# A change to a kernel

A Trainium2 kernel in raw Bass. Each change is traced through the code before it is run; then its result is given, and at the end why.

## The inputs

From the reference program:

~~~python
kernel_name = 'mk_decoder_preln_d1_seqx_r8_4970b2'
~~~

The reference program's inputs, by name, type and shape:

~~~text
x: float32 [4, 256, 256]
ctx_1024: float32 [4, 256, 128]
L0_attn_Wq: float32 [2048, 256]
L0_attn_Wk: float32 [512, 256]
L0_attn_Wv: float32 [512, 256]
L0_attn_Wo: float32 [256, 2048]
L0_xattn_in_proj_w: float32 [256, 128]
L0_xattn_conv_w: float32 [256, 4]
L0_xattn_conv_b: float32 [256]
L0_xattn_x_proj_w: float32 [40, 256]
L0_xattn_dt_proj_w: float32 [256, 8]
L0_xattn_dt_proj_b: float32 [256]
L0_xattn_A_log: float32 [256, 16]
L0_xattn_D: float32 [256]
L0_ffn_wq_gate: int32 [704, 256]
L0_ffn_s_gate: float32 [704]
L0_ffn_wq_up: int32 [704, 256]
L0_ffn_s_up: float32 [704]
L0_ffn_wq_down: int32 [256, 704]
L0_ffn_s_down: float32 [256]
~~~

## The kernel

This version passes the check below. Parts that the changes do not touch are left out, as marked.

~~~python
from contextlib import ExitStack
import numpy as np
import concourse.bass as bass
from concourse import mybir
F32 = mybir.dt.float32
BF16 = mybir.dt.bfloat16
I32 = mybir.dt.int32
ALU = mybir.AluOpType
ACT = mybir.ActivationFunctionType
AX = mybir.AxisListType
P = 128
B, S, HID = 4, 256, 256
H, KVH, HD = 32, 8, 64
GRP = H // KVH
TB = S // P
KT = HID // P
UNITS = B * KVH
ROT = (GRP + 1) * HD
QKC = ROT + HD
GC = (GRP + 2) * HD
NS = 16
DM = 128
DI = 256
EB = DI // P
DC = 4
DR = 8
XR = DR + 2 * NS
L = B * S
HF = 704
HT = -(-HF // P)
HP = [min(P, HF - P * i) for i in range(HT)]
EPS = 1e-5
ZERO_POINT = 128.0
MASKED = -3.0e38
LAG = 4
LAST_SCANS = [1, 2, 2, 2, 2, 2, 1, 0]
NPAR = DC + 3 + NS
def decoder_layer(nc, x, ctx_t, wqkv_t, wo_t, cos_t, sin_t, inproj_t, ssm_par, xproj_t, dtproj_t,
                  wgate_t, wup_t, wdown_t, s_gate, s_up, s_down, bc_scratch, out):
    ctx = ExitStack()
    with ctx:
        def sb(name, shape, dt=F32):
            return ctx.enter_context(nc.sbuf_tensor(name, shape, dt))
        def sem(name):
            return ctx.enter_context(nc.semaphore(name))
        wqkv = sb("wqkv", [P, KT, KVH, GC])
        wo = sb("wo", [P, H // 2, HID])
        wgu_i = sb("wgu_i", [P, 2, KT, HF], I32)
        wgu = wgu_i[:].bitcast(F32)
        wdn_i = sb("wdn_i", [P, HT, HID], I32)
        wdn = wdn_i[:].bitcast(F32)
        sgu = sb("sgu", [P, 2, HT])
        sdn = sb("sdn", [P, HID])
        cos_s = sb("cos_s", [P, TB, ROT])
        sin_s = sb("sin_s", [P, TB, ROT])
# ... lines 56 to 100 left out
        xdbl = attn_t[:].rearrange("p a s -> p (a s)")[0:XR, 3 * L:4 * L]
        flat_n = qkn[:].rearrange("p r t n -> p (r t n)")
        flat_t = qkt[:].rearrange("p r k s -> p (r k s)")
        sz = flat_n[:, 0:TB * HID].rearrange("p (t n) -> p t n", t=TB)
        gz = flat_n[:, TB * HID:2 * TB * HID].rearrange("p (t n) -> p t n", t=TB)
        xh2 = flat_t[:, 0:TB * HID].rearrange("p (t n) -> p t n", t=TB)
        xh2_t = flat_t[:, TB * HID:2 * TB * HID].rearrange("p (k n) -> p k n", k=KT)
        gate = ropec[:].rearrange("p t n -> p (t n)")[:, 0:2 * S].rearrange("p (r s) -> p r s", r=2)
        hid_t = prob1[:].rearrange("p a b s -> p (a b s)")[:, 0:HT * S].rearrange(
            "p (h s) -> p h s", h=HT)
        ps_s = ctx.enter_context(nc.psum_tensor("ps_s", [P, 3, 512], F32))
        ps_r = ctx.enter_context(nc.psum_tensor("ps_r", [P, 2, 512], F32))
        ps_p = ctx.enter_context(nc.psum_tensor("ps_p", [P, 2, 512], F32))
        ps_o = ctx.enter_context(nc.psum_tensor("ps_o", [P, 512], F32))
        x_in, ssm_in, wqkv_in, tab_in, wo_in, ffn_in = (
            sem(n) for n in ("x_in", "ssm_in", "wqkv_in", "tab_in", "wo_in", "ffn_in"))
        wqkv_in2, ctx_in, par_in = sem("wqkv_in2"), sem("ctx_in"), sem("par_in")
        bc_out, bc_in0, bc_in1, out_done = (sem(n) for n in ("bc_out", "bc_in0", "bc_in1", "out_done"))
        bc_in = [bc_in0, bc_in1]
        consts = sem("consts")
        ln_stat, ln_rstd, ln_x = sem("ln_stat"), sem("ln_rstd"), sem("ln_x")
        xt_ps, xt_sb, xt_ready = sem("xt_ps"), sem("xt_sb"), sem("xt_ready")
        v_chain, p_chain = sem("v_chain"), sem("p_chain")
# ... lines 124 to 135 left out
        wo_done = sem("wo_done")
# ... lines 137 to 156 left out
        gt_ps, x2_done, st2_done, r2_done = sem("gt_ps"), sem("x2_done"), sem("st2_done"), sem("r2_done")
        xh2_done, x2t_ps, x2t_sb = sem("xh2_done"), sem("x2t_ps"), sem("x2t_sb")
        bn2_done = sem("bn2_done")
        gu_ps, gate_done, hid_done = sem("gu_ps"), sem("gate_done"), sem("hid_done")
        dn_ps, res_done = sem("dn_ps"), sem("res_done")
        wq_done = sem("wq_done")
        LAST = B - 1
        def scans(b, g):
            if g < 0:
                return [(b, g - LAG)]
            if isinstance(b, int) and b == LAST:
                at = sum(LAST_SCANS[:g]) - LAG
                return [(b, at + i) for i in range(LAST_SCANS[g])]
            return [(b, g - LAG)] if not isinstance(b, int) or b * KVH + g >= LAG else []
# ... lines 171 to 173 left out
        def _(sp):
            sp.dma_start(xs[:], x.rearrange("(t p) n -> p t n", p=P)).then_inc(x_in, 16)
            sp.dma_start(xproj[:], xproj_t.rearrange("(e p) n -> p e n", p=P)).then_inc(ssm_in, 16)
            sp.dma_start(dtproj[:], dtproj_t).then_inc(ssm_in, 16)
            w = wqkv_t.rearrange("(k p) g n -> p k g n", p=P)
            sp.dma_start(wqkv[:, :, 0:2, :], w[:, :, 0:2, :]).then_inc(wqkv_in, 16)
            sp.dma_start(cos_s[:], cos_t.rearrange("(t p) n -> p t n", p=P)).then_inc(tab_in, 16)
            sp.dma_start(sin_s[:], sin_t.rearrange("(t p) n -> p t n", p=P)).then_inc(tab_in, 16)
            sp.dma_start(wqkv[:, :, 2:KVH, :], w[:, :, 2:KVH, :]).then_inc(wqkv_in2, 16)
            sp.wait_ge(xdbl_sb, 2)
            sp.dma_start(bc_scratch, xdbl[DR:XR, :]).then_inc(bc_out, 16)
            sp.wait_ge(bc_out, 16)
            def load_bc(n):
                for c in range(2):
                    sp.dma_start(bc[:, n, c, :], bc_scratch[c * NS + n:c * NS + n + 1, :].to_broadcast([P, L])
                                 ).then_inc(bc_in[n], 16)
            load_bc(0)
            sp.dma_start(wo[:], wo_t.rearrange("(k p) n -> p k n", p=P)).then_inc(wo_in, 16)
            for i, w in enumerate((wgate_t, wup_t)):
                sp.dma_start(wgu_i[:, i, :, :], w.rearrange("(k p) n -> p k n", p=P)).then_inc(ffn_in, 16)
            full = P * (HT - 1)
            sp.dma_start(wdn_i[:, 0:HT - 1, :], wdown_t[0:full, :].rearrange("(k p) n -> p k n", p=P)
                         ).then_inc(ffn_in, 16)
            sp.dma_start(wdn_i[0:HP[-1], HT - 1, :], wdown_t[full:HF, :]).then_inc(ffn_in, 16)
            for i, s in enumerate((s_gate, s_up)):
                with nc.allow_non_contiguous_dma(reason="704 scales, once"):
                    sp.dma_start(sgu[:, i, 0:HT - 1], s[0:full].rearrange("(k p) -> p k", p=P)
                                 ).then_inc(ffn_in, 16)
                    sp.dma_start(sgu[0:HP[-1], i, HT - 1:HT], s[full:HF].rearrange("(p k) -> p k", k=1)
                                 ).then_inc(ffn_in, 16)
            sp.dma_start(sdn[:], s_down.rearrange("(a n) -> a n", a=1).to_broadcast([P, HID])
                         ).then_inc(ffn_in, 16)
            sp.wait_ge(ssm_ready, 5)
            load_bc(1)
            with sp.Fori(0, NS // 2 - 1) as j:
                for k in range(2):
                    sp.wait_ge(hc_done, j * 4 + 2 * k + 2)
                    for c in range(2):
                        sp.dma_start(bc[:, k, c, :],
                                     bc_scratch[bass.ds(j * 2 + (c * NS + k + 2), 1), :].to_broadcast([P, L])
                                     ).then_inc(bc_in[k], 16)
            with sp.Fori(0, B) as b:
                sp.wait_ge(res_done, b + 1)
                sp.dma_start(out[bass.ds(b, 1), :, :].rearrange("b (t p) n -> p (b t) n", p=P),
                             x1[:, bass.ds(b * TB, TB), :]).then_inc(out_done, 16)
            sp.wait_ge(out_done, 16 * B)
        @block.gpsimd
        def _(pool):
# ... lines 222 to 227 left out
            nc.gpsimd.memset(conv_in[:, :, :, 0:DC - 1], 0.0).then_inc(consts, 1)
            pool.wait_ge(consts, 6)
            for m in (ident, ident_b):
                nc.gpsimd.affine_select(out=m[:], in_=m[:], compare_op=ALU.not_equal, fill=1.0, base=0,
                                        pattern=[[-1, P]], channel_multiplier=1).then_inc(consts, 1)
            m0 = mask_diag[:].rearrange("p (h k) -> p h k", h=GRP)
            nc.gpsimd.affine_select(out=m0, in_=m0, compare_op=ALU.is_ge, fill=MASKED, base=0,
                                    pattern=[[0, GRP], [-1, P]], channel_multiplier=1).then_inc(consts, 1)
            pool.wait_ge(ln_stat, B * TB)
            nc.gpsimd.tensor_scalar(rstd[:], mv[:, :, 1], EPS, 1.0, ALU.add, ALU.mult).then_inc(p_chain, 1)
            pool.wait_ge(p_chain, 1)
            nc.gpsimd.tensor_tensor(rstd[:], rstd[:], half[:], ALU.pow).then_inc(ln_rstd, 1)
            by_batch = lambda v: v.rearrange("p (b s) -> p b s", b=B)
            acc, tap = by_batch(du[:, 1, :]), by_batch(y[:, 1, :])
            pool.wait_ge(par_in, 16)
            pool.wait_ge(inp_sb, 2 * EB)
            nc.gpsimd.tensor_scalar(acc, conv_in[:, 1, :, 0:S], par[:, 1, 0:1], par[:, 1, DC:DC + 1],
                                    ALU.mult, ALU.add).then_inc(conv_done1, 1)
            for j in range(1, DC):
                if j > 1:
                    pool.wait_ge(conv_done1, 2 * j - 1)
                nc.gpsimd.tensor_scalar(tap, conv_in[:, 1, :, j:j + S], par[:, 1, j:j + 1], 1.0,
                                        ALU.mult, ALU.mult).then_inc(conv_done1, 1)
                pool.wait_ge(conv_done1, 2 * j)
                nc.gpsimd.tensor_tensor(acc, acc, tap, ALU.add).then_inc(conv_done1, 1)
            nc.gpsimd.memset(rsum[:], 0.0).then_inc(state_free, 1)
            nc.gpsimd.memset(rinv[:], 0.0).then_inc(state_free, 1)
            def add_rope(b, g):
                u = mulof(b, KVH) + g
                for t in range(TB):
                    pool.wait_ge(rope_mul, u * 4 + 2 * (t + 1))
                    if t == 0 and not (isinstance(b, int) and 8 * b + g < 2):
                        pool.wait_ge(qkt_done, u * 2 - 2)
                    o = qkn[:, g % 2, t, :]
                    nc.gpsimd.tensor_tensor(o[:, 0:ROT], ropec[:, t, :], ropes[:, t, :], ALU.add
                                            ).then_inc(rope_add, 1)
                    nc.gpsimd.tensor_tensor(o[:, ROT:QKC], ropec[:, t, ROT - HD:], ropes[:, t, ROT - HD:],
                                            ALU.add).then_inc(rope_add, 1)
            def normalise(b, g):
                u = mulof(b, KVH) + g
                pool.wait_ge(consts, 9)
                pool.wait_ge(rinv_done, u + 1)
                for h in range(GRP):
                    nc.gpsimd.tensor_scalar(prob0[:, g % 2, h, :], prob0[:, g % 2, h, :],
                                            rinv[:, g % 2, h:h + 1], 1.0, ALU.mult, ALU.mult
                                            ).then_inc(norm_done, 1)
                for h in range(GRP):
                    nc.gpsimd.tensor_scalar(prob1[:, g % 2, h, :], prob1[:, g % 2, h, :],
                                            rinv[:, g % 2, GRP + h:GRP + h + 1], 1.0, ALU.mult, ALU.mult
                                            ).then_inc(norm_done, 1)
            def add_y(b, g):
                u = mulof(b, KVH) + g
                pool.wait_ge(hc_done, u + 1)
                pool.wait_ge(state_free, u + 1)
                nc.gpsimd.tensor_tensor(y[:, g % 2, :], y[:, g % 2, :], state[:, g % 2, :], ALU.add
                                        ).then_inc(state_free, 1)
            add_rope(0, 0)
            add_rope(0, 1)
            normalise(0, 0)
            def x1_rstd(lo, hi, step):
                r = rstd1[:, lo * TB:hi * TB]
                pool.wait_ge(st1_done, hi * TB)
                nc.gpsimd.tensor_scalar(r, mv1[:, lo * TB:hi * TB, 1], EPS, 1.0, ALU.add, ALU.mult
                                        ).then_inc(p_chain, 1)
                pool.wait_ge(p_chain, step)
                nc.gpsimd.tensor_tensor(r, r, half[:, lo * TB:hi * TB], ALU.pow).then_inc(r1_done, 1)
            def batch(b, first, last):
                for g in range(KVH):
                    if not (last and g + 2 >= KVH):
                        add_rope(b, g + 2)
                    if not (first and g == 0):
                        for v in scans(b, g - 1):
                            add_y(*v)
                    if not (last and g + 1 >= KVH):
                        normalise(b, g + 1)
                    if last and g == 2:
                        x1_rstd(0, LAST, 2)
            batch(0, True, False)
            with pool.Fori(1, LAST) as b:
                batch(b, False, False)
            batch(LAST, False, True)
            def ffn_rstd(b):
                pool.wait_ge(st2_done, mulof(b, TB) + TB)
                nc.gpsimd.tensor_tensor(rstd2[:], mv2[:, :, 1], eps[:], ALU.add).then_inc(p_chain, 1)
                pool.wait_ge(p_chain, b + (4 if not isinstance(b, int) else 3))
                nc.gpsimd.tensor_tensor(rstd2[:], rstd2[:], half[:, 0:TB], ALU.pow).then_inc(r2_done, 1)
            ffn_rstd(0)
            x1_rstd(LAST, B, 4)
            with pool.Fori(1, B) as b:
                ffn_rstd(b)
        @block.scalar
        def _(act):
            def copy_qkt(b, g):
                u = mulof(b, KVH) + g
                slot = g - 2
                for t in range(TB):
                    act.wait_ge(qkt_done, u * 2 + t + 1)
                    bank = (5 * slot + 3 + t) % 2
                    nc.scalar.activation(qkt[:, g % 2, :, t * P:(t + 1) * P],
                                         ps_r[:, bank, 0:3 * P].rearrange("p (k s) -> p k s", k=3), ACT.Copy
                                         ).then_inc(qkt_copied, 1)
            def exps(b, g, part):
                u = mulof(b, KVH) + g
                act.wait_ge(nmax_done, u * 3 + 3 - part)
                r = g % 2
                for k in range(GRP if part == 0 else 2):
# ... lines 334 to 340 left out
            def copy_pt(b, g, fill):
                u = mulof(b, KVH) + g
                act.wait_ge(pt_done, u * 3 + fill + 1)
                nc.scalar.activation(pt[:, fill, :], ps_r[:, (5 * g + fill) % 2, :], ACT.Copy
                                     ).then_inc(pt_act, 1)
            def copy_attn(b, g):
                u = mulof(b, KVH) + g
                act.wait_ge(pv_done, u + 1)
                if g == 0 and not (isinstance(b, int) and b == 0):
                    act.wait_ge(wo_done, b + 1)
                nc.scalar.activation(attn_t[:, 2 * g:2 * g + 2, :],
                                     ps_o[:].rearrange("p (k s) -> p k s", k=2), ACT.Copy
                                     ).then_inc(attn_copied, 1)
            def decays(b, g):
                u = mulof(b, KVH) + g
                n = b * (KVH // 2) + g // 2
                act.wait_ge(decay_free, u + 1)
                nc.scalar.activation(
                    decay[:, g % 2, :].rearrange("p (b s) -> p b s", b=B)[:, :, 1:],
                    delta[:, g % 2, :].rearrange("p (b s) -> p b s", b=B)[:, :, 1:],
                    ACT.Exp, scale=a_neg[:, g % 2, bass.ds(n, 1)]).then_inc(decay_done, 1)
# ... lines 362 to 365 left out
            act.sem_inc(attn_copied, 1)
            act.wait_ge(consts, 6)
            for i in range(2 * EB):
                e, h = divmod(i, 2)
# ... lines 370 to 390 left out
            def prepare_scan(g):
                for e in range(EB):
                    if g == 0:
                        act.wait_ge(dt_v, 2 * (e + 1))
                        nc.scalar.activation(decay[:, e, :], delta[:, e, :], ACT.Abs).then_inc(sp_e, 1)
                        act.wait_ge(sp_e, 2 * e + 1)
                        nc.scalar.activation(decay[:, e, :], decay[:, e, :], ACT.Exp, scale=-1.0
                                             ).then_inc(sp_e, 1)
                    elif g == 1:
                        act.wait_ge(sp_w, e + 1)
                        nc.scalar.activation(y[:, e, :], state[:, e, :], ACT.Ln).then_inc(sp_l, 1)
                if g == LAG - 1:
                    act.wait_ge(ssm_ready, 5)
            act.wait_ge(bc_out, 16)
            def batch(b, first, last):
                for g in range(KVH):
                    copy_pt(b, g, 0)
                    nxt = not (last and g + 1 >= KVH)
                    if nxt:
                        exps(b, g + 1, 2)
                    copy_pt(b, g, 2)
                    if nxt:
                        exps(b, g + 1, 1)
                        exps(b, g + 1, 0)
                    if not (last and g + 2 >= KVH):
                        copy_qkt(b, g + 2)
                    copy_attn(b, g)
                    if first and g < LAG:
                        prepare_scan(g)
                    if last:
                        for v in scans(b, g + 1) if g + 1 < KVH else []:
                            decays(*v)
                        if g == KVH - 2:
                            act.wait_ge(r1_done, 2)
                            silu_z(0)
                    elif not first or g + 1 >= LAG:
                        decays(b, g + 1 - LAG)
            def silu_z(b):
                if not (isinstance(b, int) and b == 0):
                    act.wait_ge(gz_done, b)
                for t in range(TB):
                    nc.scalar.activation(sz[:, t, :], x1[:, bass.ds(b * TB + t, 1), :], ACT.Silu,
                                         bias=nmr1[:, bass.ds(b * TB + t, 1)],
                                         scale=rstd1[:, bass.ds(b * TB + t, 1)]).then_inc(sz_done, 1)
            def copy_x2t(b):
                act.wait_ge(x2t_ps, b + 1)
                nc.scalar.activation(xh2_t, ps_r[:, 1, :].rearrange("p (k s) -> p k s", k=KT),
                                     ACT.Copy).then_inc(x2t_sb, 1)
            def gates(b):
                for i in range(HT):
                    act.wait_ge(gu_ps, b * HT + i + 1)
                    if not (isinstance(b, int) and b == 0 and i < 2):
                        act.wait_ge(hid_done, b * HT + i - 1)
                    m = HP[i]
                    nc.scalar.activation(gate[0:m, i % 2, :], ps_s[0:m, i % 3, 0:S], ACT.Silu,
                                         scale=sgu[0:m, 0, i:i + 1]).then_inc(gate_done, 1)
            def ffn(b, last):
                if not last:
                    silu_z(b + 1)
                gates(b)
                if not last:
                    copy_x2t(b + 1)
            batch(0, True, False)
            with act.Fori(1, LAST) as b:
                batch(b, False, False)
            batch(LAST, False, True)
            copy_x2t(0)
            act.wait_ge(ffn_in, 16 * 9)
            ffn(0, False)
            act.wait_ge(r1_done, 4)
            with act.Fori(1, LAST) as b:
                ffn(b, False)
            ffn(LAST, True)
        @block.vector
        def _(dve):
            chain = [0]
            def then(ins):
                chain[0] += 1
                ins.then_inc(v_chain, 1)
                dve.wait_ge(v_chain, chain[0])
# ... lines 471 to 481 left out
            for i in range(B * TB):
                nc.vector.tensor_scalar(x1[:, i, :], xs[:, i, :], mv[:, i, 0:1], rstd[:, i:i + 1],
                                        ALU.subtract, ALU.mult).then_inc(ln_x, 1)
            dve.wait_ge(xt_sb, 1)
            nc.vector.tensor_copy(xt[:], xt_all[:, :, 0:S]).then_inc(xt_ready, 1)
            def rope(b, g):
                u = mulof(b, KVH) + g
                for t in range(TB):
# ... lines 490 to 492 left out
                    q = ps_p[:, t, 0:ROT]
                    nc.vector.tensor_tensor(ropec[:, t, :], q, cos_s[:, t, :], ALU.mult).then_inc(rope_mul, 1)
                    swapped = q.rearrange("p (h two d) -> p h two d", two=2, d=HD // 2)[:, :, ::-1, :]
                    nc.vector.tensor_tensor(
                        ropes[:, t, :].rearrange("p (h two d) -> p h two d", two=2, d=HD // 2), swapped,
                        sin_s[:, t, :].rearrange("p (h two d) -> p h two d", two=2, d=HD // 2),
                        ALU.mult).then_inc(rope_mul, 1)
                    nc.vector.tensor_copy(vv[:, g % 4, t, :], ps_p[:, t, ROT:GC]).then_inc(v_copied, 1)
            def negmax(b, g):
                u = mulof(b, KVH) + g
                for part in (2, 1, 0):
                    dve.wait_ge(score_done, u * 3 + 3 - part)
                    k, c = (GRP, 0) if part == 0 else (2, GRP + 2 * (part - 1))
                    nc.vector.tensor_reduce(nmax[:, g % 2, c:c + k],
                                            ps_s[:, part, :].rearrange("p (k s) -> p k s", k=k),
                                            AX.X, ALU.max, negate=True).then_inc(nmax_done, 1)
            def reciprocals(b, g):
                u = mulof(b, KVH) + g
                dve.wait_ge(exp_done, u * 8 + 8)
                if not (isinstance(b, int) and 8 * b + g < 2):
                    dve.wait_ge(norm_done, u * 8 - 7)
                nc.vector.reciprocal(rinv[:, g % 2, :], rsum[:, g % 2, :]).then_inc(rinv_done, 1)
# ... lines 515 to 533 left out
            def prepare_scan(g):
                if g == 1:
# ... lines 536 to 541 left out
                    for e in range(EB):
                        dve.wait_ge(sp_w, e + 1)
                        nc.vector.scalar_tensor_tensor(decay[:, e, :], state[:, e, :], 1.0, decay[:, e, :],
                                                       ALU.subtract, ALU.subtract).then_inc(sp_c, 1)
                if g >= 2:
                    e = g - 2
# ... lines 548 to 559 left out
            def drive(b, g):
                u = mulof(b, KVH) + g
                n = b * (KVH // 2) + g // 2
                r = (g // 2) % 2
                dve.wait_ge(bc_in[r], (b * 2 + g // 4 + 1) * 32)
                dve.wait_ge(state_free, u + 1)
                nc.vector.tensor_tensor(state[:, g % 2, :], du[:, g % 2, :], bc[:, r, 0, :], ALU.mult
                                        ).then_inc(drive_done, 1)
            def scan(b, g):
                u = mulof(b, KVH) + g
                dve.wait_ge(drive_done, u + 1)
                dve.wait_ge(decay_done, u + 1)
                nc.vector.tensor_tensor_scan(state[:, g % 2, :], decay[:, g % 2, :], state[:, g % 2, :], 0.0,
                                             ALU.mult, ALU.add).then_inc(decay_free, 1)
            def times_c(b, g):
                u = mulof(b, KVH) + g
                dve.wait_ge(decay_free, u + 3)
                nc.vector.tensor_tensor(state[:, g % 2, :], state[:, g % 2, :],
                                        bc[:, (g // 2) % 2, 1, :], ALU.mult).then_inc(hc_done, 1)
            def copy_pt(b, g):
                u = mulof(b, KVH) + g
                dve.wait_ge(pt_done, u * 3 + 2)
                nc.vector.tensor_copy(pt[:, 1, :], ps_r[:, (5 * g + 1) % 2, :]).then_inc(pt_dve, 1)
            def next_x(b):
                dve.wait_ge(proj_done, b * 16 + 16)
                nc.vector.tensor_copy(xt[:], xt_all[:, :, bass.ds((b + 1) * S, S)]).then_inc(xt_ready, 1)
            def add_attention(b):
                dve.wait_ge(wo_done, b + 2)
                nc.vector.tensor_tensor(x1[:, bass.ds(b * TB, TB), :],
                                        ps_o[:].rearrange("p (t n) -> p t n", t=TB),
                                        xs[:, bass.ds(b * TB, TB), :], ALU.add).then_inc(x1_done, 1)
            def dequantise():
                dve.wait_ge(ffn_in, 16 * 9)
                nc.vector.tensor_scalar(wgu, wgu_i[:], ZERO_POINT, None, ALU.subtract).then_inc(wq_done, 1)
                for i in range(HT):
                    m = HP[i]
                    nc.vector.scalar_tensor_tensor(wdn[0:m, i, :], wdn_i[0:m, i, :], ZERO_POINT,
                                                   sdn[0:m, :], ALU.subtract, ALU.mult).then_inc(wq_done, 1)
            def x1_stats(lo, hi):
                dve.wait_ge(x1_done, 1 + hi)
                for i in range(lo * TB, hi * TB):
                    nc.vector.bn_stats(stats[:, i, :], x1[:, i, :]).then_inc(v_chain, 1)
                chain[0] += (hi - lo) * TB
                dve.wait_ge(v_chain, chain[0])
                for i in range(lo * TB, hi * TB):
                    nc.vector.bn_aggr(mv1[:, i, :], stats[:, i, :]).then_inc(st1_done, 1)
            def x1_nmr(lo, hi, step):
                dve.wait_ge(r1_done, step)
                nc.vector.scalar_tensor_tensor(nmr1[:, lo * TB:hi * TB], mv1[:, lo * TB:hi * TB, 0], -1.0,
                                               rstd1[:, lo * TB:hi * TB], ALU.mult, ALU.mult
                                               ).then_inc(r1_done, 1)
            def batch(b, first, last):
                for g in range(KVH):
                    if not (last and g + 2 >= KVH):
                        rope(b, g + 2)
                    if not (last and g + 1 >= KVH):
                        negmax(b, g + 1)
                    if g == 0 and not first:
                        add_attention(b - 1)
                    copy_pt(b, g)
                    units = scans(b, g)
                    if units:
                        drive(*units[0])
                        scan(*units[0])
                    if not (last and g + 1 >= KVH):
                        reciprocals(b, g + 1)
                    if units:
                        times_c(*units[0])
                    for v in units[1:]:
                        drive(*v)
                        scan(*v)
                        times_c(*v)
                    if first and g < LAG:
                        prepare_scan(g)
                    if g == 4 and not last:
                        next_x(b)
                    if last and g == 1:
                        x1_stats(0, LAST)
                    if last and g == 3:
                        x1_nmr(0, LAST, 1)
                    if last and g == KVH - 2:
                        dequantise()
            dve.wait_ge(xt_sb, B)
            batch(0, True, False)
            with dve.Fori(1, LAST) as b:
                batch(b, False, False)
            batch(LAST, False, True)
            dve.wait_ge(state_free, UNITS + 2)
            def gate_z(b):
                dve.wait_ge(sz_done, b * TB + TB)
                if not (isinstance(b, int) and b == 0):
                    dve.wait_ge(gt_ps, b)
                nc.vector.tensor_tensor(gz, y[:, :, bass.ds(b * S, S)], sz, ALU.mult).then_inc(gz_done, 1)
            def norm_x2(b):
                dve.wait_ge(gt_ps, b + 1)
                nc.vector.tensor_tensor(xs[:, bass.ds(b * TB, TB), :],
                                        ps_r[:, 0, :].rearrange("p (t n) -> p t n", t=TB),
                                        x1[:, bass.ds(b * TB, TB), :], ALU.add).then_inc(x2_done, 1)
                dve.wait_ge(x1_done, 2)
                dve.wait_ge(x2_done, b + 1)
                for t in range(TB):
                    nc.vector.bn_stats(stats[:, t, :], xs[:, bass.ds(b * TB + t, 1), :].rearrange(
                        "p a n -> p (a n)")).then_inc(bn2_done, 1)
                dve.wait_ge(x1_done, 2)
                dve.wait_ge(bn2_done, b * TB + TB)
                for t in range(TB):
                    nc.vector.bn_aggr(mv2[:, t, :], stats[:, t, :]).then_inc(st2_done, 1)
                dve.wait_ge(r2_done, b + 1)
                dve.wait_ge(st2_done, b * TB + TB)
                for t in range(TB):
                    nc.vector.tensor_scalar(xh2[:, t, :], xs[:, bass.ds(b * TB + t, 1), :], mv2[:, t, 0:1],
                                            rstd2[:, t:t + 1], ALU.subtract, ALU.mult).then_inc(xh2_done, 1)
            def hidden(b):
                for i in range(HT):
                    m = HP[i]
                    dve.wait_ge(gate_done, b * HT + i + 1)
                    if i == 0 and not (isinstance(b, int) and b == 0):
                        dve.wait_ge(dn_ps, b * TB)
                    nc.vector.scalar_tensor_tensor(hid_t[0:m, i, :], ps_s[0:m, i % 3, S:2 * S],
                                                   sgu[0:m, 1, i:i + 1], gate[0:m, i % 2, :],
                                                   ALU.mult, ALU.mult).then_inc(hid_done, 1)
            def result(b):
                dve.wait_ge(dn_ps, b * TB + TB)
                nc.vector.tensor_tensor(x1[:, bass.ds(b * TB, TB), :], ps_p[:, :, 0:HID],
                                        xs[:, bass.ds(b * TB, TB), :], ALU.add).then_inc(res_done, 1)
            def ffn(b, last):
                if not last:
                    gate_z(b + 1)
                hidden(b)
                if not last:
                    norm_x2(b + 1)
                result(b)
            gate_z(0)
            norm_x2(0)
            add_attention(LAST)
            x1_stats(LAST, B)
            x1_nmr(LAST, B, 3)
            ffn(0, False)
            with dve.Fori(1, LAST) as b:
                ffn(b, False)
            ffn(LAST, True)
        @block.tensor
        def _(pe):
            pe.sem_inc(wo_done, 1)
# ... lines 704 to 721 left out
            def project(b, g):
                u = mulof(b, KVH) + g
                gg = g % KVH
                if gg == 0:
                    pe.wait_ge(xt_ready, b + 1 + g // KVH)
                for t in range(TB):
                    if not (isinstance(b, int) and 8 * b + g < 1):
                        pe.wait_ge(rope_mul, u * 4 - 2 * (TB - 1 - t))
                        pe.wait_ge(v_copied, u * 2 - (TB - 1 - t))
                    for k in range(KT):
                        last = nc.tensor.matmul(ps_p[:, t, 0:GC], xt[:, k, t * P:(t + 1) * P],
                                                wqkv[:, k, gg, :], start=(k == 0), stop=(k == KT - 1))
                    last.then_inc(proj_done, 1)
            def transpose_qk(b, g):
                u = mulof(b, KVH) + g
                slot = g - 2
                for t in range(TB):
                    pe.wait_ge(rope_add, u * 4 + 2 * (t + 1))
                    bank = (5 * slot + 3 + t) % 2
                    if t == 0:
                        if isinstance(b, int) and b == 0 and g == 0:
                            pe.wait_ge(xt_sb, B)
                        else:
                            pe.wait_ge(qkt_copied, u * 2)
                        if slot >= 0:
                            pe.wait_ge(pt_dve, u)
                    elif slot >= 0:
                        pe.wait_ge(pt_act, u * 2 - 1)
                    for k in range(3):
                        last = nc.tensor.transpose(ps_r[:, bank, k * P:(k + 1) * P],
                                                   qkn[:, g % 2, t, k * P:(k + 1) * P], ident[:])
                    last.then_inc(qkt_done, 1)
# ... lines 754 to 758 left out
                def dot(bank, col, h, t, keys, start=False):
                    lo = (h % 2) * HD
                    return nc.tensor.matmul(ps_s[:, bank, col:col + keys],
                                            qkt[lo:lo + HD, r, h // 2, t * P:(t + 1) * P],
                                            qkt[lo:lo + HD, r, 2, 0:keys], start=start, stop=False)
                def mask(bank):
                    if bank == 0:
                        o, m = ps_s[:, 0, :], mask_diag[:]
                    else:
                        o = ps_s[:, bank, :].rearrange("p (h t k) -> p h t k", h=2, t=TB)[:, :, 1, :]
                        m = mask_diag[:, 0:2 * P].rearrange("p (h k) -> p h k", h=2)
                    nc.tensor.matmul(o, ident_b[:], m, start=False, stop=True).then_inc(score_done, 1)
# ... lines 771 to 809 left out
            def values(b, g):
                u = mulof(b, KVH) + g
                if not (isinstance(b, int) and 8 * b + g < 1):
                    pe.wait_ge(attn_copied, u + 1)
                    if g == 0:
                        pe.wait_ge(x1_done, b + 1)
                pe.wait_ge(v_copied, u * 2 + 2)
                pe.wait_ge(pt_act, u * 2 + 3)
                pe.wait_ge(pt_dve, u + 2)
                for pair in range(GRP // 2):
                    for part in range(2):
                        for odd in range(2):
                            o = ps_o[odd * HD:(odd + 1) * HD, :]
                            if part == 0:
                                last = nc.tensor.matmul(o[:, pair * S:(pair + 1) * S], vv[:, g % 4, 0, :],
                                                        pt[:, pair, odd * S:(odd + 1) * S], start=True, stop=False)
                            else:
                                h = 2 * pair + odd
                                last = nc.tensor.matmul(o[:, pair * S + P:(pair + 1) * S], vv[:, g % 4, 1, :],
                                                        pt[:, 2, h * P:(h + 1) * P], start=False, stop=True)
                last.then_inc(pv_done, 1)
            def out_project(b):
                pe.wait_ge(wo_in, 16)
                pe.wait_ge(attn_copied, b * 8 + 9)
                for t in range(TB):
                    for k in range(H // 2):
                        last = nc.tensor.matmul(ps_o[:, t * HID:(t + 1) * HID], attn_t[:, k, t * P:(t + 1) * P],
                                                wo[:, k, :], start=(k == 0), stop=(k == H // 2 - 1))
                last.then_inc(wo_done, 1)
            pe.wait_ge(wqkv_in, 16)
            project(0, 0)
            project(0, 1)
            transpose_qk(0, 0)
            transpose_qk(0, 1)
            pe.wait_ge(ssm_in, 32)
# ... lines 845 to 864 left out
            def batch(b, first, last):
                for g in range(KVH):
                    if not (last and g + 1 >= KVH):
                        scores(b, g + 1)
                    if g == 0 and not first:
                        out_project(b - 1)
                    transpose_p(b, g, not (last and g + 1 >= KVH))
                    if not (last and g + 3 >= KVH):
                        project(b, g + 3)
                    if not (last and g + 2 >= KVH):
                        transpose_qk(b, g + 2)
                    values(b, g)
                if last:
                    transpose_gz(0)
                    out_project(b)
            def transpose_gz(b):
                pe.wait_ge(gz_done, b + 1)
                if isinstance(b, int) and b == 0:
                    pe.wait_ge(pt_dve, 1 + UNITS)
                    pe.wait_ge(pt_act, 1 + 2 * UNITS)
                else:
                    pe.wait_ge(x2_done, b)
                for lt in range(TB):
                    for et in range(EB):
                        last = nc.tensor.transpose(ps_r[:, 0, lt * HID + et * P:lt * HID + (et + 1) * P],
                                                   gz[:, et, lt * P:(lt + 1) * P], ident[:])
                last.then_inc(gt_ps, 1)
            def transpose_x2(b):
                pe.wait_ge(xh2_done, b * TB + TB)
                if not (isinstance(b, int) and b == 0):
                    pe.wait_ge(x2t_sb, b)
                for k in range(KT):
                    for t in range(TB):
                        last = nc.tensor.transpose(ps_r[:, 1, k * S + t * P:k * S + (t + 1) * P],
                                                   xh2[:, t, k * P:(k + 1) * P], ident[:])
                last.then_inc(x2t_ps, 1)
            def gate_up(b):
                pe.wait_ge(x2t_sb, b + 1)
                for i in range(HT):
                    m = HP[i]
                    if not (isinstance(b, int) and b == 0 and i < 3):
                        pe.wait_ge(hid_done, b * HT + i - 2)
                    for w in range(2):
                        for k in range(KT):
                            last = nc.tensor.matmul(ps_s[0:m, i % 3, w * S:(w + 1) * S],
                                                    wgu[:, w, k, i * P:i * P + m], xh2_t[:, k, :],
                                                    start=(k == 0), stop=(k == KT - 1))
                    last.then_inc(gu_ps, 1)
            def down(b):
                pe.wait_ge(hid_done, b * HT + HT)
                if not (isinstance(b, int) and b == 0):
                    pe.wait_ge(res_done, b)
                for t in range(TB):
                    for i in range(HT):
                        m = HP[i]
                        last = nc.tensor.matmul(ps_p[:, t, 0:HID], hid_t[0:m, i, t * P:(t + 1) * P],
                                                wdn[0:m, i, :], start=(i == 0), stop=(i == HT - 1))
                    last.then_inc(dn_ps, 1)
            def ffn(b, last):
                if not last:
                    transpose_gz(b + 1)
                gate_up(b)
                down(b)
                if not last:
                    transpose_x2(b + 1)
            batch(0, True, False)
            with pe.Fori(1, LAST) as b:
                batch(b, False, False)
            batch(LAST, False, True)
            pe.wait_ge(wq_done, 1 + HT)
            transpose_x2(0)
            ffn(0, False)
            with pe.Fori(1, LAST) as b:
                ffn(b, False)
            ffn(LAST, True)
def kernel(x, ctx_1024, L0_attn_Wq, L0_attn_Wk, L0_attn_Wv, L0_attn_Wo, L0_xattn_in_proj_w, L0_xattn_conv_w,
# ... lines 941 to 949 left out
    cos_t = (np.tile(cos, (1, 2 * (GRP + 1))) * scale).astype(np.float32)
    sin_t = (np.tile(np.concatenate([-sin, sin], 1), (1, GRP + 1)) * scale).astype(np.float32)
# ... lines 952 to 974 left out
    args = [nc.dram_tensor(k, v.shape, mybir.dt.from_np(v.dtype), kind="ExternalInput").ap()
            for k, v in arrays.items()]
    bc_scratch = nc.dram_tensor("bc_scratch", (2 * NS, L), F32, kind="Internal").ap()
    out = nc.dram_tensor("out", (B, S, HID), F32, kind="ExternalOutput").ap()
# ... lines 979 to 982 left out
~~~

## The check

Each version is built for the chip and then run in the instruction-level simulator with its race detector on. The run must end, and the outputs must be finite and agree with the reference within bounds. A version can fail by a data race, a semaphore race, a deadlock, NaN or inf, wrong values, a read of memory that it has not written, or a refusal by the build. The simulator fills memory that was never written with NaN and refuses most reads of bytes that still belong to an earlier tile.

## Change 1, to the kernel above

~~~diff
--- before.py
+++ after.py
@@ -4,6 +4,7 @@
 from concourse import mybir
 F32 = mybir.dt.float32
 BF16 = mybir.dt.bfloat16
+F16 = mybir.dt.float16
 I32 = mybir.dt.int32
 ALU = mybir.AluOpType
 ACT = mybir.ActivationFunctionType
@@ -33,7 +34,7 @@
 ZERO_POINT = 128.0
 MASKED = -3.0e38
 LAG = 4
-LAST_SCANS = [1, 2, 2, 2, 2, 2, 1, 0]
+LAST_SCANS = [1, 1, 1, 2, 1, 2, 2, 2]
 NPAR = DC + 3 + NS
 def decoder_layer(nc, x, ctx_t, wqkv_t, wo_t, cos_t, sin_t, inproj_t, ssm_par, xproj_t, dtproj_t,
                   wgate_t, wup_t, wdown_t, s_gate, s_up, s_down, bc_scratch, out):
@@ -45,8 +46,8 @@
             return ctx.enter_context(nc.semaphore(name))
         wqkv = sb("wqkv", [P, KT, KVH, GC])
         wo = sb("wo", [P, H // 2, HID])
-        wgu_i = sb("wgu_i", [P, 2, KT, HF], I32)
-        wgu = wgu_i[:].bitcast(F32)
+        wgu_i = sb("wgu_i", [P, KT, HF], I32)
+        wgu = sb("wgu", [P, 2, KT, HF], F16)
         wdn_i = sb("wdn_i", [P, HT, HID], I32)
         wdn = wdn_i[:].bitcast(F32)
         sgu = sb("sgu", [P, 2, HT])
@@ -104,7 +105,7 @@
         sz = flat_n[:, 0:TB * HID].rearrange("p (t n) -> p t n", t=TB)
         gz = flat_n[:, TB * HID:2 * TB * HID].rearrange("p (t n) -> p t n", t=TB)
         xh2 = flat_t[:, 0:TB * HID].rearrange("p (t n) -> p t n", t=TB)
-        xh2_t = flat_t[:, TB * HID:2 * TB * HID].rearrange("p (k n) -> p k n", k=KT)
+        xh2_t = flat_t[:, TB * HID:2 * TB * HID].bitcast(F16).rearrange("p (c k n) -> p c k n", c=2, k=KT)
         gate = ropec[:].rearrange("p t n -> p (t n)")[:, 0:2 * S].rearrange("p (r s) -> p r s", r=2)
         hid_t = prob1[:].rearrange("p a b s -> p (a b s)")[:, 0:HT * S].rearrange(
             "p (h s) -> p h s", h=HT)
@@ -114,6 +115,7 @@
         ps_o = ctx.enter_context(nc.psum_tensor("ps_o", [P, 512], F32))
         x_in, ssm_in, wqkv_in, tab_in, wo_in, ffn_in = (
             sem(n) for n in ("x_in", "ssm_in", "wqkv_in", "tab_in", "wo_in", "ffn_in"))
+        up_in = sem("up_in")
         wqkv_in2, ctx_in, par_in = sem("wqkv_in2"), sem("ctx_in"), sem("par_in")
         bc_out, bc_in0, bc_in1, out_done = (sem(n) for n in ("bc_out", "bc_in0", "bc_in1", "out_done"))
         bc_in = [bc_in0, bc_in1]
@@ -160,6 +162,7 @@
         gu_ps, gate_done, hid_done = sem("gu_ps"), sem("gate_done"), sem("hid_done")
         dn_ps, res_done = sem("dn_ps"), sem("res_done")
         wq_done = sem("wq_done")
+        x2lo_done = sem("x2lo_done")
         LAST = B - 1
         def scans(b, g):
             if g < 0:
@@ -189,8 +192,7 @@
                                  ).then_inc(bc_in[n], 16)
             load_bc(0)
             sp.dma_start(wo[:], wo_t.rearrange("(k p) n -> p k n", p=P)).then_inc(wo_in, 16)
-            for i, w in enumerate((wgate_t, wup_t)):
-                sp.dma_start(wgu_i[:, i, :, :], w.rearrange("(k p) n -> p k n", p=P)).then_inc(ffn_in, 16)
+            sp.dma_start(wgu_i[:], wgate_t.rearrange("(k p) n -> p k n", p=P)).then_inc(ffn_in, 16)
             full = P * (HT - 1)
             sp.dma_start(wdn_i[:, 0:HT - 1, :], wdown_t[0:full, :].rearrange("(k p) n -> p k n", p=P)
                          ).then_inc(ffn_in, 16)
@@ -205,6 +207,8 @@
                          ).then_inc(ffn_in, 16)
             sp.wait_ge(ssm_ready, 5)
             load_bc(1)
+            sp.wait_ge(wq_done, 1)
+            sp.dma_start(wgu_i[:], wup_t.rearrange("(k p) n -> p k n", p=P)).then_inc(up_in, 16)
             with sp.Fori(0, NS // 2 - 1) as j:
                 for k in range(2):
                     sp.wait_ge(hc_done, j * 4 + 2 * k + 2)
@@ -306,14 +310,17 @@
             with pool.Fori(1, LAST) as b:
                 batch(b, False, False)
             batch(LAST, False, True)
+            for v in scans(LAST, KVH - 1):
+                add_y(*v)
             def ffn_rstd(b):
                 pool.wait_ge(st2_done, mulof(b, TB) + TB)
                 nc.gpsimd.tensor_tensor(rstd2[:], mv2[:, :, 1], eps[:], ALU.add).then_inc(p_chain, 1)
                 pool.wait_ge(p_chain, b + (4 if not isinstance(b, int) else 3))
                 nc.gpsimd.tensor_tensor(rstd2[:], rstd2[:], half[:, 0:TB], ALU.pow).then_inc(r2_done, 1)
             ffn_rstd(0)
-            x1_rstd(LAST, B, 4)
-            with pool.Fori(1, B) as b:
+            ffn_rstd(1)
+            x1_rstd(LAST, B, 5)
+            with pool.Fori(2, B) as b:
                 ffn_rstd(b)
         @block.scalar
         def _(act):
@@ -434,7 +441,7 @@
                                          scale=rstd1[:, bass.ds(b * TB + t, 1)]).then_inc(sz_done, 1)
             def copy_x2t(b):
                 act.wait_ge(x2t_ps, b + 1)
-                nc.scalar.activation(xh2_t, ps_r[:, 1, :].rearrange("p (k s) -> p k s", k=KT),
+                nc.scalar.activation(xh2_t[:, 0, :, :], ps_r[:, 1, :].rearrange("p (k s) -> p k s", k=KT),
                                      ACT.Copy).then_inc(x2t_sb, 1)
             def gates(b):
                 for i in range(HT):
@@ -455,7 +462,7 @@
                 batch(b, False, False)
             batch(LAST, False, True)
             copy_x2t(0)
-            act.wait_ge(ffn_in, 16 * 9)
+            act.wait_ge(ffn_in, 16 * 8)
             ffn(0, False)
             act.wait_ge(r1_done, 4)
             with act.Fori(1, LAST) as b:
@@ -588,9 +595,14 @@
                 nc.vector.tensor_tensor(x1[:, bass.ds(b * TB, TB), :],
                                         ps_o[:].rearrange("p (t n) -> p t n", t=TB),
                                         xs[:, bass.ds(b * TB, TB), :], ALU.add).then_inc(x1_done, 1)
-            def dequantise():
-                dve.wait_ge(ffn_in, 16 * 9)
-                nc.vector.tensor_scalar(wgu, wgu_i[:], ZERO_POINT, None, ALU.subtract).then_inc(wq_done, 1)
+            def dequantise_gate():
+                dve.wait_ge(ffn_in, 16 * 8)
+                nc.vector.tensor_scalar(wgu[:, 0, :, :], wgu_i[:], ZERO_POINT, None, ALU.subtract
+                                        ).then_inc(wq_done, 1)
+            def dequantise_up_down():
+                dve.wait_ge(up_in, 16)
+                nc.vector.tensor_scalar(wgu[:, 1, :, :], wgu_i[:], ZERO_POINT, None, ALU.subtract
+                                        ).then_inc(wq_done, 1)
                 for i in range(HT):
                     m = HP[i]
                     nc.vector.scalar_tensor_tensor(wdn[0:m, i, :], wdn_i[0:m, i, :], ZERO_POINT,
@@ -637,8 +649,10 @@
                         x1_stats(0, LAST)
                     if last and g == 3:
                         x1_nmr(0, LAST, 1)
-                    if last and g == KVH - 2:
-                        dequantise()
+                    if first and g == KVH - 3:
+                        dequantise_gate()
+                    if first and g == KVH - 1:
+                        dequantise_up_down()
             dve.wait_ge(xt_sb, B)
             batch(0, True, False)
             with dve.Fori(1, LAST) as b:
@@ -650,7 +664,7 @@
                 if not (isinstance(b, int) and b == 0):
                     dve.wait_ge(gt_ps, b)
                 nc.vector.tensor_tensor(gz, y[:, :, bass.ds(b * S, S)], sz, ALU.mult).then_inc(gz_done, 1)
-            def norm_x2(b):
+            def sum_x2(b):
                 dve.wait_ge(gt_ps, b + 1)
                 nc.vector.tensor_tensor(xs[:, bass.ds(b * TB, TB), :],
                                         ps_r[:, 0, :].rearrange("p (t n) -> p t n", t=TB),
@@ -664,20 +678,24 @@
                 dve.wait_ge(bn2_done, b * TB + TB)
                 for t in range(TB):
                     nc.vector.bn_aggr(mv2[:, t, :], stats[:, t, :]).then_inc(st2_done, 1)
+            def norm_x2(b):
                 dve.wait_ge(r2_done, b + 1)
                 dve.wait_ge(st2_done, b * TB + TB)
                 for t in range(TB):
                     nc.vector.tensor_scalar(xh2[:, t, :], xs[:, bass.ds(b * TB + t, 1), :], mv2[:, t, 0:1],
                                             rstd2[:, t:t + 1], ALU.subtract, ALU.mult).then_inc(xh2_done, 1)
-            def hidden(b):
-                for i in range(HT):
-                    m = HP[i]
-                    dve.wait_ge(gate_done, b * HT + i + 1)
-                    if i == 0 and not (isinstance(b, int) and b == 0):
-                        dve.wait_ge(dn_ps, b * TB)
-                    nc.vector.scalar_tensor_tensor(hid_t[0:m, i, :], ps_s[0:m, i % 3, S:2 * S],
-                                                   sgu[0:m, 1, i:i + 1], gate[0:m, i % 2, :],
-                                                   ALU.mult, ALU.mult).then_inc(hid_done, 1)
+            def split_x2(b):
+                dve.wait_ge(x2t_sb, b + 1)
+                nc.vector.tensor_tensor(xh2_t[:, 1, :, :], ps_r[:, 1, :].rearrange("p (k s) -> p k s", k=KT),
+                                        xh2_t[:, 0, :, :], ALU.subtract).then_inc(x2lo_done, 1)
+            def hidden(b, i):
+                m = HP[i]
+                dve.wait_ge(gate_done, b * HT + i + 1)
+                if i == 0 and not (isinstance(b, int) and b == 0):
+                    dve.wait_ge(dn_ps, b * TB)
+                nc.vector.scalar_tensor_tensor(hid_t[0:m, i, :], ps_s[0:m, i % 3, S:2 * S],
+                                               sgu[0:m, 1, i:i + 1], gate[0:m, i % 2, :],
+                                               ALU.mult, ALU.mult).then_inc(hid_done, 1)
             def result(b):
                 dve.wait_ge(dn_ps, b * TB + TB)
                 nc.vector.tensor_tensor(x1[:, bass.ds(b * TB, TB), :], ps_p[:, :, 0:HID],
@@ -685,16 +703,23 @@
             def ffn(b, last):
                 if not last:
                     gate_z(b + 1)
-                hidden(b)
+                for i in range(HT):
+                    hidden(b, i)
+                    if i == 2 and not last:
+                        sum_x2(b + 1)
+                    if i == 4 and not last:
+                        norm_x2(b + 1)
                 if not last:
-                    norm_x2(b + 1)
+                    split_x2(b + 1)
                 result(b)
             gate_z(0)
+            sum_x2(0)
             norm_x2(0)
+            split_x2(0)
+            ffn(0, False)
             add_attention(LAST)
             x1_stats(LAST, B)
             x1_nmr(LAST, B, 3)
-            ffn(0, False)
             with dve.Fori(1, LAST) as b:
                 ffn(b, False)
             ffn(LAST, True)
@@ -828,14 +853,15 @@
                                 last = nc.tensor.matmul(o[:, pair * S + P:(pair + 1) * S], vv[:, g % 4, 1, :],
                                                         pt[:, 2, h * P:(h + 1) * P], start=False, stop=True)
                 last.then_inc(pv_done, 1)
-            def out_project(b):
+            def out_project(b, blocks=range(TB)):
                 pe.wait_ge(wo_in, 16)
                 pe.wait_ge(attn_copied, b * 8 + 9)
-                for t in range(TB):
+                for t in blocks:
                     for k in range(H // 2):
                         last = nc.tensor.matmul(ps_o[:, t * HID:(t + 1) * HID], attn_t[:, k, t * P:(t + 1) * P],
                                                 wo[:, k, :], start=(k == 0), stop=(k == H // 2 - 1))
-                last.then_inc(wo_done, 1)
+                if t == TB - 1:
+                    last.then_inc(wo_done, 1)
             pe.wait_ge(wqkv_in, 16)
             project(0, 0)
             project(0, 1)
@@ -875,8 +901,9 @@
                         transpose_qk(b, g + 2)
                     values(b, g)
                 if last:
+                    out_project(b, [0])
                     transpose_gz(0)
-                    out_project(b)
+                    out_project(b, [1])
             def transpose_gz(b):
                 pe.wait_ge(gz_done, b + 1)
                 if isinstance(b, int) and b == 0:
@@ -892,23 +919,25 @@
             def transpose_x2(b):
                 pe.wait_ge(xh2_done, b * TB + TB)
                 if not (isinstance(b, int) and b == 0):
-                    pe.wait_ge(x2t_sb, b)
+                    pe.wait_ge(x2lo_done, b)
                 for k in range(KT):
                     for t in range(TB):
                         last = nc.tensor.transpose(ps_r[:, 1, k * S + t * P:k * S + (t + 1) * P],
                                                    xh2[:, t, k * P:(k + 1) * P], ident[:])
                 last.then_inc(x2t_ps, 1)
-            def gate_up(b):
-                pe.wait_ge(x2t_sb, b + 1)
-                for i in range(HT):
+            def gate_up(b, tiles):
+                pe.wait_ge(x2lo_done, b + 1)
+                for i in tiles:
                     m = HP[i]
                     if not (isinstance(b, int) and b == 0 and i < 3):
                         pe.wait_ge(hid_done, b * HT + i - 2)
                     for w in range(2):
                         for k in range(KT):
-                            last = nc.tensor.matmul(ps_s[0:m, i % 3, w * S:(w + 1) * S],
-                                                    wgu[:, w, k, i * P:i * P + m], xh2_t[:, k, :],
-                                                    start=(k == 0), stop=(k == KT - 1))
+                            for c in range(2):
+                                last = nc.tensor.matmul(ps_s[0:m, i % 3, w * S:(w + 1) * S],
+                                                        wgu[:, w, k, i * P:i * P + m], xh2_t[:, c, k, :],
+                                                        start=(k == 0 and c == 0),
+                                                        stop=(k == KT - 1 and c == 1))
                     last.then_inc(gu_ps, 1)
             def down(b):
                 pe.wait_ge(hid_done, b * HT + HT)
@@ -921,17 +950,18 @@
                                                 wdn[0:m, i, :], start=(i == 0), stop=(i == HT - 1))
                     last.then_inc(dn_ps, 1)
             def ffn(b, last):
+                gate_up(b, range(0, 3))
                 if not last:
                     transpose_gz(b + 1)
-                gate_up(b)
-                down(b)
+                gate_up(b, range(3, HT))
                 if not last:
                     transpose_x2(b + 1)
+                down(b)
             batch(0, True, False)
             with pe.Fori(1, LAST) as b:
                 batch(b, False, False)
             batch(LAST, False, True)
-            pe.wait_ge(wq_done, 1 + HT)
+            pe.wait_ge(wq_done, 2 + HT)
             transpose_x2(0)
             ffn(0, False)
             with pe.Fori(1, LAST) as b:
~~~

### Trace

1. Hunks in order.
- F16 is named. LAST_SCANS becomes [1,1,1,2,1,2,2,2].
- `wgu_i` halves to [P,KT,HF]; `wgu` becomes its own F16 tensor. `xh2_t` becomes an F16 view with a hi/lo index c. Semaphores `up_in` and `x2lo_done` are new.
- SP: the gate load stays early, and the up load reuses `wgu_i` after `wq_done` 1.
- Pool: trailing add_y for step 7, `ffn_rstd(1)` before `x1_rstd(LAST, B, 5)`, loop from 2.
- Scalar: copy_x2t writes c=0; the ffn_in count is 8.
- Vector: dequantise splits and moves to batch 0. sum_x2, norm_x2 and split_x2 are separated and interleaved with hidden. The last add_attention, stats and nmr follow ffn(0).
- Tensor: out_project splits around transpose_gz(0), gate_up gains c and tile ranges, transpose_x2 precedes down, and the wq_done count is 2+HT.

2. Does LAST_SCANS cover every unit? Its sum is 12 = KVH+LAG. For LAST=3 the steps scan u=20; 21; 22; 23,24; 25; 26,27; 28,29; 30,31. Scalar issues the decays for step g+1 at step g; step 0's unit 20 comes from `decays(b, g + 1 - LAG)` of batch 2, g=7. Pool adds scans(g-1) at step g, and `for v in scans(LAST, KVH - 1): add_y(*v)` supplies 30 and 31. `state_free` ends at 2+32=34, which is `UNITS + 2`.

3. Can the doubled steps deadlock? At vector step 6 the second drive, u=29, waits state_free 30, so add_y through 27. Pool does 26,27 at its step 6, before normalise(7), after vector step 5's times_c. Decays for 30,31 wait decay_free 31 and 32. From `times_c` waiting u+3, the count starts at 2, so scans 28 and 29 suffice, both at vector step 6. Scalar has by then issued exps(7), so reciprocals(7) is not held. At step 7, drive(31) needs add_y(29), which pool does at step 7. No cycle appears.

4. Are bc slots still refilled? Unit 24 waits bc_in0 at (3*2+0+1)*32=224, the seventh pair of loads. That is j=5, which waits hc_done 22, units 20 and 21. Batch 0 scans only units 0..3, served by load_bc(0) and load_bc(1). So SP standing at `sp.wait_ge(wq_done, 1)` before its loop holds nobody: vector reaches dequantise_gate at g=5 without a reload.

5. Weight loads. ffn_in receives gate 1, wdn 2, sgu 4, sdn 1 = 8 loads, 128 = 16*8, all issued before the ssm_ready wait. wq_done's first increment is the gate conversion itself, attached to the instruction that reads `wgu_i`, so the up DMA overwrites bytes already read. The up conversion at g=7 waits `up_in` 16, the full count. The total is 1+1+6=8=`2 + HT`, awaited by tensor before transpose_x2(0) and the first gate_up. Every `wgu` byte is therefore written first.

6. Space and dtypes. The old `wgu_i` took 11264 bytes per partition; the new pair takes 5632+5632, so there is no growth. Integer weights minus 128 are exact in fp16 in the 8-bit range which the zero point implies. Both matmul operands are F16. `xh2_t`: 512 fp32 words become 1024 halves = 2*2*256. Lines 56 to 100, which declare qkt and could name wgu_i, are left out; no printed line uses the old shape. The split has one PSUM input and one SBUF input, both starting at partition 0, and writes SBUF; the Trainium skill's PSUM page allows at most one tensor input from PSUM.

7. Is the value right? hi=fp16(x), lo=fp16(x-hi), and the four matmuls over (k,c) sum W*hi+W*lo in fp32. start occurs only at k=0,c=0. The w=1 start clears the bank's bits after the w=0 group has completed in tensor order, so nothing of w=0 is lost.

8. split_x2 hazards. It waits x2t_sb b+1, so the scalar read of ps_r bank 1 and the write of hi are over. The next transpose_x2(b+1) waits x2lo_done b+1, so bank 1 is free of both readers. Could copy_x2t(b+1) overwrite hi while gate_up(b) reads it? It follows gates(b), whose last wait is gu_ps (b+1)*6; lo is written after x2t_sb, later still. norm_x2(b+1) rewrites xh2 after split_x2(b) has seen transpose_x2(b) complete.

9. FFN order, b=0. Tensor: tiles 0..2, transpose_gz(1), tiles 3..5, transpose_x2(1), down(0). Vector: gate_z(1), hidden 0..2, sum_x2(1), hidden 3,4, norm_x2(1), hidden 5, split_x2(1), result(0).
- transpose_gz(1) waits gz_done 2 and x2_done 1, both available. sum_x2(1) waits gt_ps 2.
- Tile 3 waits hid_done 1, tile 5 waits 3; all come before sum_x2.
- transpose_x2(1) waits xh2_done 4 and x2lo_done 1. split_x2(1) waits x2t_sb 2, and scalar is there after gates(0).
- result(0) waits dn_ps 2, which down(0) gives after hid_done 6.

For b=1, hidden 0 waits dn_ps 2 and down waits res_done 1; b=3 omits the next-batch parts on all engines. No cycle.

10. Pool counters. p_chain: 1, 2, then ffn_rstd(0) waits 3, ffn_rstd(1) waits 4, x1_rstd waits 5, and loop b=2 makes 6 and waits 6, b=3 seven. Vector's norm_x2(1) inside ffn(0) needs r2_done 2, which pool issues before waiting st1_done 8. With the old pool order this would have locked; the moved ffn_rstd(1) closes it. rstd2 is rewritten only after sum_x2(1)'s bn_aggr, behind norm_x2(0), whose reads split_x2(0) already chained through x2t_sb.

11. Late last attention. out_project([0]) waits attn_copied 33, so ps_o has been copied out. [1] alone increments wo_done to 5, matching LAST+2. ps_o has no later writer. add_attention(3) reads xs batch 3 before sum_x2(3) changes it. Scalar waits r1_done 4 only after ffn(0); vector's ffn(0) needs only scalar's ffn(0). silu_z(3) comes in ffn(2), afterwards. stats 6..7 do not meet stats 0..1.

12. No fault was found. The riskiest new access is the reuse of ps_r bank 1 by a second reader, closed by `pe.wait_ge(x2lo_done, b)`; next is the wgu_i reload, closed by `sp.wait_ge(wq_done, 1)`. Residual risk lies in the left-out declarations and in the widened bitcast. The forecast is that it passes.

Verdict before the run: it passes the check (chance of passing: 84 in 100).

### Result

The version passed the check.

## Why change 1 passed

A near version deadlocked:

~~~text
DeadlockException: Deadlock detected!
simulate(): machine quiescent with 12 timeline(s) still parked — deadlock:
  The program has branches, so an instruction said to be still to come may never run.
  Core 0: DVE is stuck at I-2801 (EventSemaphore, just before kernel.py:664): state_free (Sem160) is 32 and must be >= 34. Everything found on this core that adds to it has run; PL I-776 (TensorTensor, kernel.py:286) is the last in program order.
[cut]
~~~

From that version to this one:

~~~diff
--- before.py
+++ after.py
@@ -311,4 +311,6 @@
                 batch(b, False, False)
             batch(LAST, False, True)
+            for v in scans(LAST, KVH - 1):
+                add_y(*v)
             def ffn_rstd(b):
                 pool.wait_ge(st2_done, mulof(b, TB) + TB)
~~~

`LAST_SCANS = [1, 1, 1, 2, 1, 2, 2, 2]` moves the final scans, units 30 and 31, to step 7 of the last batch. Pool's `batch` runs one step behind: at step g it does `for v in scans(b, g - 1): add_y(*v)`, so its step 7 adds only units 28 and 29. Nothing inside `batch` adds `scans(LAST, 7)`.

The two lines after `batch(LAST, False, True)`, `for v in scans(LAST, KVH - 1):` and `add_y(*v)`, close this. Two memsets and 32 `add_y` calls bring `state_free` to 34, which meets `dve.wait_ge(state_free, UNITS + 2)`.

The near version differs by exactly those lines. Its message has the vector engine stuck with `state_free` at 32 and needing 34, and says that everything found on that core that adds to it has run, the last being a Pool `TensorTensor`. That is two memsets plus 30 additions: units 30 and 31 are missing. In the kernel before the change the list ended in 0, so step 7 scanned nothing and the lagging loop sufficed.

The deciding rule comes from the code: the increments that can ever run must reach the awaited count. The message confirms it.

On a chip. No chip run of this version is shown, and a pass in the simulator leaves that open.

The trace in hindsight. The forecast was right. Step 2 decided it: it traced the unit list, named the trailing `add_y` for units 30 and 31, and summed `state_free` to 34. Step 12 nevertheless ranked other accesses as riskiest.

Step 8 has one false phrase: `gates(b)`, "whose last wait is gu_ps (b+1)*6". That is the last `gu_ps` wait; the last wait in `gates` is on `hid_done`, at b*6+4. Its conclusion stands.

The doubts of step 6 and step 12 about left-out declarations and the `bitcast(F16)` view rested on unprinted lines; the pass settles them for this check.

To carry over. When a change moves work into the last step of a loop whose consumer on another engine lags by one step, check that the consumer drains that step after the loop, and recount the semaphore total that the next phase awaits.
